# ConvNeXt V2 block, then fixed-point 3x3 depthwise convolution with power-of-two weights

A Trainium2 kernel in raw Bass, and a series of changes to it. Each change is traced through the code, then its result is given.

Stage a computes the 7x7 depthwise convolution as Toeplitz matmuls: the tensor engine transposes row pairs, multiplies float32r high and low parts, and transposes back, while the vector engine and GPSIMD keep running LayerNorm statistics over the 96 channels. A middle stage loops over 16 images in 7 chunks of 448 pixels: scaling by the broadcast inverse deviation, the up matmul, Gelu, GRN sums, the down matmul, the residual and a floor to fixed point. Stage c repeats the convolution scheme with a 3x3 kernel of signed powers of two. Two SBUF arenas are carved twice, once for the convolution stages and once for the middle stage, so their buffers share bytes. Every engine has its own program, and counting semaphores order all of them, with two-slot buffers indexed by parity.

## The inputs

The reference program's inputs, by name, type and shape:

~~~text
x: float32 [16, 96, 56, 56]
L0_conv_dw_w: float32 [96, 1, 7, 7]
L0_conv_dw_b: float32 [96]
L0_conv_ln_w: float32 [96]
L0_conv_ln_b: float32 [96]
L0_conv_w1: float32 [96, 384]
L0_conv_b1: float32 [384]
L0_conv_grn_gamma: float32 [384]
L0_conv_grn_beta: float32 [384]
L0_conv_w2: float32 [384, 96]
L0_conv_b2: float32 [96]
L1_conv_weight: float32 [96, 1, 3, 3]
L1_conv_bias: float32 [96]
~~~

## The kernel

This version passes the check below.

~~~python
from contextlib import ExitStack
import numpy as np
import concourse.bass as bass
from concourse import mybir
ALU = mybir.AluOpType
ACT = mybir.ActivationFunctionType
AX = mybir.AxisListType
F32 = mybir.dt.float32
F32R = mybir.dt.float32r
BF16 = mybir.dt.bfloat16
I32 = mybir.dt.int32
U32 = mybir.dt.uint32
NIMG, C, H, W = 16, 96, 56, 56
HID = 4 * C
HW = H * W
PAIR = 2 * W
NPAIR = H // 2
JP = NPAIR + 1
CB = 4
RUN = 4 * W
NRUN = H // 4
CR = CB * NRUN
CM = 2 * CR
NI2 = NIMG // 2
IG = 4
G = NIMG // IG
NBATCH = C // CB
NBODY = NBATCH // 2
HALO = 2
SLOTS = NPAIR + 2 * HALO
NPIX = NIMG * NPAIR
NCOL = NIMG * JP
LSTEP = 64
TW = 2 * LSTEP
LPAD = LSTEP
CH = 448
NCH = HW // CH
MT = HID // 128
FIX = 65536.0
AHEAD = ((0, 1), (2,), (3,), ())
LN_EPS = 1e-6
GRN_EPS = 1e-6
SQ_SPLIT = 4
SQ_WIDE = SQ_SPLIT * CH
Z_USES = ((NCH + 1) // 2, NCH // 2)
LEAD = 2
BLEAD = 1
def need(eng, sem, value):
    if isinstance(value, int) and value <= 0:
        return
    eng.wait_ge(sem, value)
def forwards(v, n):
    (part, (bank, _), (step, _)) = v.ap
    return bass.AP(tensor=v.tensor, offset=v.offset + LSTEP - 1,
                   ap=[part, [LSTEP, n], [bank, 2], [-1, W]])
def z_slot(p, t):
    return 2 * p + t % 2
def build(nc, x, dw_w, dw_b, ln_w, ln_b, w1, b1, grn_gamma, grn_beta, w2, b2, cw, cb, out):
    y_dram = nc.dram_tensor("y_scratch", (NIMG, C, H, W), F32)
    z_dram = nc.dram_tensor("z_scratch", (NIMG, C, H, W), F32)
    st_dram = nc.dram_tensor("stats_scratch", (2, NIMG, HW), F32)
    KA, KC = 4, 2
    lines_a = nc.dram_tensor("lines_a", (LPAD + C * TW * KA + TW + LPAD,), F32)
    lines_c = nc.dram_tensor("lines_c", (LPAD + C * TW * KC + TW + LPAD,), F32)
    with ExitStack() as ctx:
        def sb(name, shape, dt=F32):
            return ctx.enter_context(nc.sbuf_tensor(name, shape, dt))
        def sem(name):
            return ctx.enter_context(nc.semaphore(name))
        ident = sb("ident", [128, 128])
        ones = sb("ones", [128, 128])
        pick = sb("pick", [2, C], F32R)
        halves = sb("halves", [128, MT])
        bias_a = sb("bias_a", [TW, C])
        bias_c = sb("bias_c", [TW, C])
        rk = sb("rk", [TW, C])
        ck = sb("ck", [TW, C])
        w1h = sb("w1h", [C, HID], F32R)
        w1l = sb("w1l", [C, HID], F32R)
        b1t = sb("b1t", [128, MT])
        b1g = sb("b1g", [128, MT])
        w2r = sb("w2r", [128, MT, C])
        w2s = sb("w2s", [128, 2, MT, C])
        gam = sb("gam", [128, MT])
        bet = sb("bet", [128, MT])
        lnw = sb("lnw", [C, 1])
        lnb = sb("lnb", [C, 1])
        b2c = sb("b2c", [C, 1])
        cvec = sb("cvec", [C, 1])
        ss = sb("ss", [128, 2, MT, 2])
        ss3 = sb("ss3", [128, MT])
        gx = sb("gx", [128, MT])
        gsum = sb("gsum", [128, 1])
        gden = sb("gden", [128, 1])
        grec = sb("grec", [128, 1])
        gnx = sb("gnx", [128, MT])
        gsc = sb("gsc", [128, MT])
        ARENA, ARENA_R = 28672, 18816
        arena = sb("arena", [128, ARENA])
        arena_r = sb("arena_r", [128, ARENA_R], F32R)
        class Carve:
            def __init__(self, region, limit):
                self.region, self.limit, self.at = region, limit, 0
            def __call__(self, parts, *dims):
                size = int(np.prod(dims))
                v = self.region[0:parts, self.at:self.at + size]
                self.at += size
                assert self.at <= self.limit, self.at
                if len(dims) > 1:
                    names = "abcdef"[:len(dims)]
                    v = v.rearrange(f"p ({' '.join(names)}) -> p {' '.join(names)}",
                                    **{n: d for n, d in zip(names[1:], dims[1:])})
                return v
        conv, conv_r = Carve(arena, ARENA), Carve(arena_r, ARENA_R)
        xin = conv(CM, 2, NI2, RUN)
        toep = conv(PAIR, 2, CB, KA * TW)
        toep_h = conv_r(PAIR, 2, CB, KA * TW)
        toep_l = conv_r(PAIR, 2, CB, KA * TW)
        xt_h = conv_r(PAIR, 2, CB, SLOTS, NIMG)
        xt_l = conv_r(PAIR, 2, CB, SLOTS, NIMG)
        yt = conv(TW, 2, NI2, 2, 2, CB * NRUN)
        ost = conv(CM, 2, NI2, RUN)
        mean = conv(TW, NPIX)
        m2 = conv(TW, NPIX)
        dev = conv(TW, NPIX)
        dsq = conv(TW, 2, NPIX)
        rstd = conv(TW, NPIX)
        var = conv(TW, NPIX)
        root = conv(TW, NPIX)
        rstd_in = conv(TW, NPIX)
        res1 = conv(IG * NPAIR, G * PAIR)
        wa = conv(C, 49)
        wc = conv(C, 9)
        wc1 = conv(C, 9)
        wc2 = conv(C, 9)
        wc3 = conv(C, 9)
        la = conv(C, KA * TW)
        lc = conv(C, KC * TW)
        w1r = conv(C, HID)
        w1g = conv(C, HID)
        zrow = conv(1, TW + LPAD)
        bq = [conv(TW, C) for _ in range(3)]
        stb = conv_r(IG * NPAIR, 2, G * PAIR)
        mlp, mlp_r = Carve(arena, ARENA), Carve(arena_r, ARENA_R)
        yraw = mlp_r(C, 2, HW).bitcast(F32)
        rows = mlp_r(2, 2, HW)
        yh = mlp_r(C, HW)
        yl = mlp_r(C, HW)
        ct = mlp(C, 2, CH)
        xr = mlp(C, HW)
        hid = mlp(128, 2, MT, HW)
        vt = mlp(C, 2, CH)
        rt = mlp(C, 2, CH).bitcast(I32)
        dt = mlp(C, 2, CH)
        zt = mlp(C, 4, CH)
        sqd = mlp(128, SQ_WIDE // 2).bitcast(BF16)
        BANK = 512
        psum = ctx.enter_context(nc.psum_tensor("psum", [128, 8, BANK], F32))
        bank = [psum[:, i, :] for i in range(8)]
        p_in, p_conv = bank[0:2], bank[2:4]
        p_back = [psum[:, 4:6, :], psum[:, 6:8, :]]
        p_stat = psum[:, 0:2, :]
        p_h, p_rstd, p_o = bank[0:3], bank[3:5], bank[6:8]
        p_grn = [b[:, CH:CH + MT] for b in p_o]
        small_in = sem("small_in")
        dw_in = sem("dw_in")
        consts = sem("consts")
        prep = sem("prep")
        dve_chain = sem("dve_chain")
        halo = sem("halo")
        lines_made = sem("lines_made")
        lines_out = sem("lines_out")
        w1_made = sem("w1_made")
        b1_mm = sem("b1_mm")
        b1_made = sem("b1_made")
        stages = {k: {n: sem(f"{k}_{n}") for n in ("x0", "x1", "t0", "t1", "st0", "st1", "th", "tl", "tin", "xh", "xt",
                                                   "conv", "yt", "back", "out")} for k in "ac"}
        wel = sem("wel")
        m2_done = sem("m2_done")
        var_ready = sem("var_ready")
        root_ready = sem("root_ready")
        stat_in = sem("stat_in")
        stat_t = sem("stat_t")
        stat_split = sem("stat_split")
        stat_out = sem("stat_out")
        y_in = [sem("y_in0"), sem("y_in1")]
        x_in = [sem(f"x_in{t}") for t in range(NCH)]
        r_in = [sem("r_in0"), sem("r_in1")]
        bc_done = sem("bc_done")
        scale_done = sem("scale_done")
        yh_ready = sem("yh_ready")
        yn_ready = sem("yn_ready")
        xc_ready = sem("xc_ready")
        h_done = sem("h_done")
        gelu_done = sem("gelu_done")
        sq_act = sem("sq_act")
        ss_ready = sem("ss_ready")
        gx_ready = sem("gx_ready")
        gsum_done = sem("gsum_done")
        grn_step = sem("grn_step")
        w2_ready = sem("w2_ready")
        o_done = sem("o_done")
        v_ready = sem("v_ready")
        r_ready = sem("r_ready")
        d_ready = sem("d_ready")
        z_ready = sem("z_ready")
        z_out = [sem(f"z_out{i}") for i in range(4)]
        def tile_group(v, p, s, h):
            return v[:, p, :, HALO + h:HALO + NPAIR:2, IG * s:IG * s + IG].rearrange("p c m i -> p i c m")
        def bank_group(s, h):
            return p_in[s % 2][0:PAIR, IG * CR * h:IG * CR * (h + 1)].rearrange("p (i c m) -> p i c m", i=IG, c=CB)
        def rows_group(p, s):
            i = IG // 2 * s
            return ost[:, p, i:i + IG // 2, :].rearrange("p i (n r w) -> p (i n) r w", r=2, w=W)
        def bodies(eng, body, peeled=1):
            for it in range(peeled):
                body(it, it == 0, False)
            with eng.Fori(peeled, NBODY - 1) as it:
                body(it, False, False)
            body(NBODY - 1, False, True)
        def steps(eng, step):
            step(0, 0)
            step(1, 1)
            step(2, 0)
            with eng.Fori(1, (NIMG - 2) // 2) as q:
                step(2 * q + 1, 1)
                step(2 * q + 2, 0)
            step(NIMG - 1, 1)
            step(NIMG, 0)
        x_v = x.rearrange("b c h w -> b c (h w)")
        y_v = y_dram.ap().rearrange("b c h w -> b c (h w)")
        z_v = z_dram.ap().rearrange("b c h w -> b c (h w)")
        out_v = out.rearrange("b c h w -> b c (h w)")
        NSMALL = 11
        block = ctx.enter_context(nc.Block())
        @block.sync
        def _(sp):
            def load_rows(S, src, b, s):
                rows_of = src.rearrange("(i g) c (m t) -> g (c m) i t", g=2, t=RUN)
                for g in range(2):
                    sp.dma_start(xin[CR * g:CR * g + CR, s, :, :], rows_of[g][bass.ds(b * CR, CR)]).then_inc(S[f"x{s}"], 16)
            sp.dma_start(wa, dw_w.rearrange("c o h w -> c (o h w)")).then_inc(dw_in, 16)
            load_rows(stages["a"], x_v, 0, 0)
            for dst, src in ((wc, cw.rearrange("c o h w -> c (o h w)")),
                             (bias_a[:, :], dw_b.rearrange("(o c) -> o c", o=1).to_broadcast([TW, C])),
                             (bq[0], cb.rearrange("(o c) -> o c", o=1).to_broadcast([TW, C])),
                             (w1r, w1),
                             (b1t[:, :], b1.rearrange("(t p) -> p t", p=128)),
                             (w2r[:, :, :], w2.rearrange("(t p) c -> p t c", p=128)),
                             (gam[:, :], grn_gamma.rearrange("(t p) -> p t", p=128)),
                             (bet[:, :], grn_beta.rearrange("(t p) -> p t", p=128)),
                             (lnw[:, :], ln_w.rearrange("(p o) -> p o", o=1)),
                             (lnb[:, :], ln_b.rearrange("(p o) -> p o", o=1)),
                             (b2c[:, :], b2.rearrange("(p o) -> p o", o=1))):
                sp.dma_start(dst, src, allow_slow_non_contiguous=True).then_inc(small_in, 16)
            def store_lines(lines, made, kt):
                end = LPAD + C * TW * kt
                sp.dma_start(lines.ap()[LPAD:end].rearrange("(c n) -> c n", c=C), made).then_inc(lines_out, 16)
                sp.dma_start(lines.ap()[0:LPAD].rearrange("(o n) -> o n", o=1), zrow[:, 0:LPAD]).then_inc(lines_out, 16)
                sp.dma_start(lines.ap()[end:end + TW + LPAD].rearrange("(o n) -> o n", o=1), zrow).then_inc(lines_out, 16)
            sp.wait_ge(lines_made, 1)
            store_lines(lines_a, la, KA)
            sp.wait_ge(lines_out, 3 * 16)
            def load_tables(S, lines, kt, buf, b, s):
                for r in range(2):
                    shifted = bass.AP(tensor=lines, offset=b * (CB * kt * TW) + LPAD + r * LSTEP - (LSTEP - 1),
                                      ap=[[1, W], [kt * TW, CB], [1, kt * TW]])
                    sp.dma_start(buf[W * r:W * r + W, s, :, 0:kt * TW], shifted).then_inc(S[f"t{s}"], 16)
            def tables_a(b, s):
                need(sp, stages["a"]["tl"], CB * (b - 1))
                load_tables(stages["a"], lines_a, KA, toep, b, s)
            def tables_c(b, s):
                need(sp, stages["c"]["conv"], CB * (b - 1))
                load_tables(stages["c"], lines_c, KC, toep_h.bitcast(F32), b, s)
            def conv_transfers(S, src, dst, tables, ahead):
                runs_of = dst.rearrange("(i g) c (m t) -> g (c m) i t", g=2, t=RUN)
                def store(b, s):
                    sp.wait_ge(S["out"], G * b + G)
                    for g in range(2):
                        sp.dma_start(runs_of[g][bass.ds(b * CR, CR)], ost[CR * g:CR * g + CR, s, :, :]).then_inc(S[f"st{s}"], 16)
                def body(it, first, last):
                    for s in range(2):
                        b = 2 * it + s
                        if not (last and s == 1):
                            need(sp, S["tin"], G * b)
                            load_rows(S, src, b + 1, 1 - s)
                            if ahead:
                                tables(b + 1, 1 - s)
                        if not ahead:
                            tables(b, s)
                        if not (isinstance(b, int) and b < 3):
                            store(b - 3, 1 - s)
                bodies(sp, body, 2)
                for b in range(NBATCH - 3, NBATCH):
                    store(b, b % 2)
            tables_a(0, 0)
            conv_transfers(stages["a"], x_v, y_v, tables_a, True)
            sp.wait_ge(lines_made, 2)
            store_lines(lines_c, lc, KC)
            for s in range(2):
                sp.wait_ge(stages["a"][f"st{s}"], 32 * NBODY)
            sp.wait_ge(lines_out, 6 * 16)
            def load_y(i, p):
                need(sp, scale_done, NCH * (i - 1))
                sp.dma_start(yraw[:, p, :], y_v[i]).then_inc(y_in[p], 16)
            def load_stats(i, p):
                need(sp, bc_done, NCH * (i - 1))
                sp.dma_start(rows[:, p, :].bitcast(F32), st_dram.ap().rearrange("q i t -> i q t")[i]).then_inc(r_in[p], 16)
            def load_x(i, t):
                need(sp, v_ready, NCH * (i - 1) + t + 1)
                sp.dma_start(xr[:, CH * t:CH * t + CH], x_v[i][:, CH * t:CH * t + CH]).then_inc(x_in[t], 16)
            def store_z(i, p, t):
                sp.wait_ge(z_ready, NCH * i + t + 1)
                sp.dma_start(z_v[i][:, CH * t:CH * t + CH], zt[:, z_slot(p, t), :]).then_inc(z_out[z_slot(p, t)], 16)
            def step(i, p, more_y=True, more_x=True):
                if more_y:
                    load_y(i + 2, p)
                    load_stats(i + 2, p)
                for t in range(NCH):
                    store_z(i - 1, 1 - p, t)
                    if more_x:
                        load_x(i, t)
            load_y(0, 0)
            load_y(1, 1)
            sp.wait_ge(wel, 3 * C)
            for t in range(NCH):
                load_x(0, t)
            sp.wait_ge(stat_split, 1)
            sp.dma_start(st_dram.ap().rearrange("q (g i) (m t) -> (i m) (q g) t", i=IG, t=PAIR),
                         stb.rearrange("p q (g t) -> p (q g) t", g=G).bitcast(F32)).then_inc(stat_out, 16)
            sp.wait_ge(stat_out, 16)
            load_stats(0, 0)
            load_stats(1, 1)
            load_y(2, 0)
            load_stats(2, 0)
            step(1, 1)
            step(2, 0)
            with sp.Fori(1, (NIMG - 4) // 2) as q:
                step(2 * q + 1, 1)
                step(2 * q + 2, 0)
            step(NIMG - 3, 1)
            step(NIMG - 2, 0, more_y=False)
            step(NIMG - 1, 1, more_y=False)
            step(NIMG, 0, more_y=False, more_x=False)
            for k in range(4):
                sp.wait_ge(z_out[k], 16 * Z_USES[k % 2] * NIMG // 2)
            load_rows(stages["c"], z_v, 0, 0)
            sp.wait_ge(halo, 2)
            conv_transfers(stages["c"], z_v, out_v, tables_c, False)
            for s in range(2):
                sp.wait_ge(stages["c"][f"st{s}"], 32 * NBODY)
        @block.gpsimd
        def _(pool):
            pool.memset(ident[:, :], 0.0).then_inc(prep, 1)
            pool.iota(rk[:, :].bitcast(I32), pattern=[[1, C]], base=1, channel_multiplier=0).then_inc(prep, 1)
            pool.memset(ones[:, :], 1.0).then_inc(consts, 1)
            pool.memset(pick[:, :].bitcast(F32), 1.0).then_inc(consts, 1)
            pool.memset(halves[:, :], 0.5).then_inc(consts, 1)
            pool.wait_ge(prep, 2)
            pool.affine_select(out=ident[:, :], in_=ident[:, :], compare_op=ALU.not_equal, fill=1.0,
                               base=0, pattern=[[-1, 128]], channel_multiplier=1).then_inc(consts, 1)
            A = stages["a"]
            pool.wait_ge(halo, 1)
            def table_low(b, s, p):
                pool.wait_ge(A["th"], CB * b + s + 1)
                need(pool, A["conv"], CB * (b - 2) + s + 1)
                pool.tensor_tensor(toep_l[:, p, s, :], toep[:, p, s, :], toep_h[:, p, s, :].bitcast(F32), ALU.subtract).then_inc(A["tl"], 1)
            for s in range(CB):
                table_low(0, s, 0)
            def add(it, first, last):
                for k in range(2 * CB):
                    p, s = divmod(k, CB)
                    b = 2 * it + p
                    n = CB * b + s
                    if not (last and p == 1):
                        for q in AHEAD[s]:
                            table_low(b + 1, q, 1 - p)
                    pool.wait_ge(wel, 3 * n + 3)
                    need(pool, m2_done, n)
                    pool.tensor_tensor(m2, m2, dsq[:, k % 2, :], ALU.add).then_inc(m2_done, 1)
            bodies(pool, add)
            pool.wait_ge(stages["a"]["conv"], C)
            def low(i, p, t):
                n = NCH * i + t
                pool.wait_ge(yh_ready, n + 1)
                need(pool, h_done, MT * (n + 1 - NCH))
                pool.tensor_tensor(yl[:, CH * t:CH * t + CH], ct[:, (t + p) % 2, :], yh[:, CH * t:CH * t + CH].bitcast(F32),
                                   ALU.subtract).then_inc(yn_ready, 1)
            def step(i, p):
                fixed = isinstance(i, int)
                for t in range(NCH):
                    if t == NCH - 1 and not (fixed and i == NIMG):
                        pool.wait_ge(ss_ready, i + 1)
                        pool.tensor_tensor(gx[:, :], ss3[:, :], halves[:, :], ALU.pow).then_inc(gx_ready, 1)
                    if not (fixed and i >= NIMG - 1):
                        low(i + 1, 1 - p, t)
            for t in range(NCH):
                low(0, 0, t)
            steps(pool, step)
        @block.tensor
        def _(pe):
            pe.wait_ge(consts, 4)
            def bias_products():
                pe.wait_ge(small_in, 16 * NSMALL)
                pe.wait_ge(w1_made, 1)
                for t in range(MT):
                    nc.tensor.matmul(bank[6][:, t:t + 1], w1r[:, 128 * t:128 * t + 128], lnb[:, :], start=True, stop=True)
                nc.tensor.matmul(bank[6][0:C, LSTEP:LSTEP + HID], ones[0:C, 0:C], w1g, start=True, stop=True)
                for t in range(MT):
                    mm = nc.tensor.matmul(bank[7][0:C, 0:1], w2r[:, t, :], bet[:, t:t + 1], start=(t == 0), stop=(t == MT - 1))
                mm.then_inc(b1_mm, 1)
            def conv_stage(S, kt, slot0, parts, between=None):
                def tin(b, s, p):
                    n = G * b + s
                    if s == 0:
                        pe.wait_ge(S[f"x{p}"], 16 * (b - p) + 32)
                    need(pe, S["xt"], n - 1)
                    for h in range(2):
                        for i in range(IG // 2):
                            at = CM * (IG // 2 * h + i)
                            mm = nc.tensor.transpose(p_in[s % 2][0:PAIR, at:at + CM],
                                                     xin[:, p, IG // 2 * s + i, PAIR * h:PAIR * h + PAIR], ident[0:CM, 0:CM])
                    mm.then_inc(S["tin"], 1)
                def convolve(b, s, p, then_back):
                    n = CB * b + s
                    if s == 0:
                        if S is stages["a"]:
                            pe.wait_ge(S["tl"], CB * b + CB)
                        else:
                            pe.wait_ge(S[f"t{p}"], 16 * (b - p) + 32)
                        pe.wait_ge(S["xt"], G * b + G)
                    need(pe, S["yt"], n - 1)
                    todo = [(k, w, v) for k in range(kt) for w, v in parts]
                    for n, (k, w, v) in enumerate(todo):
                        if then_back and n == len(todo) - 1:
                            back_waits(b - 1, s)
                        mm = nc.tensor.matmul(p_conv[s % 2][:, 0:NCOL], w[:, p, s, TW * k:TW * k + TW],
                                              v[:, p, s, slot0 + k:slot0 + k + JP, :].rearrange("p j i -> p (j i)"),
                                              start=(n == 0), stop=(n == len(todo) - 1))
                    mm.then_inc(S["conv"], 1)
                def back_waits(b, s):
                    if s == 0:
                        pe.wait_ge(S["yt"], CB * b + CB)
                    need(pe, S["out"], G * b + s - 1)
                    if between and isinstance(b, int) and (b, s) == (0, 1):
                        pe.wait_ge(b1_made, 2)
                def back(b, s, p):
                    for n in range(IG):
                        i, h = divmod(n, 2)
                        i += IG // 2 * s
                        for r in range(2):
                            q = LSTEP * (1 - r)
                            mm = nc.tensor.transpose(p_back[s % 2][0:CM, 1 - r, LSTEP * n:LSTEP * n + LSTEP],
                                                     yt[q:q + LSTEP, p, i, (h + 1 - r) % 2].rearrange("p g m -> p (g m)"),
                                                     ident[q:q + LSTEP, q:q + LSTEP])
                    mm.then_inc(S["back"], 1)
                for s in range(G):
                    tin(0, s, 0)
                def body(it, first, last):
                    for p in range(2):
                        b = 2 * it + p
                        if between and first and p == 1:
                            between()
                        for s in range(G):
                            if not (last and p == 1):
                                for q in AHEAD[s]:
                                    tin(b + 1, q, 1 - p)
                            convolve(b, s, p, not (first and p == 0))
                            if not (first and p == 0):
                                back(b - 1, s, 1 - p)
                bodies(pe, body)
                for s in range(G):
                    back_waits(NBATCH - 1, s)
                    back(NBATCH - 1, s, 1)
            conv_stage(stages["a"], KA, 0, ((toep_h, xt_h), (toep_h, xt_l), (toep_l, xt_h)), bias_products)
            pe.wait_ge(stages["a"]["out"], C)
            pe.wait_ge(stat_in, 1)
            for g in range(G):
                for r in range(2):
                    a = LSTEP * (1 - r)
                    mm = nc.tensor.transpose(p_stat[0:IG * NPAIR, 1 - r, LSTEP * g:LSTEP * g + LSTEP],
                                             rstd_in[a:a + LSTEP, IG * NPAIR * g:IG * NPAIR * (g + 1)], ident[a:a + LSTEP, a:a + LSTEP])
            mm.then_inc(stat_t, 1)
            pe.wait_ge(stat_split, 1)
            def bcast(i, p, t):
                if t == 0:
                    pe.wait_ge(r_in[p], 8 * (i - p) + 16)
                need(pe, scale_done, NCH * i + t - 1)
                nc.tensor.matmul(p_rstd[(t + p) % 2][0:C, 0:CH], pick[:, :], rows[:, p, CH * t:CH * t + CH], start=True, stop=True).then_inc(bc_done, 1)
            def up(i, p, t):
                pe.wait_ge(yn_ready, NCH * i + t + 1)
                for m in range(MT):
                    need(pe, gelu_done, MT * (NCH * i + t) + m + 1 - MT)
                    w, cols = slice(128 * m, 128 * m + 128), slice(CH * t, CH * t + CH)
                    nc.tensor.matmul(p_h[m][:, 0:CH], w1h[:, w], yh[:, cols], start=True, stop=False)
                    nc.tensor.matmul(p_h[m][:, 0:CH], w1h[:, w], yl[:, cols], start=False, stop=False)
                    nc.tensor.matmul(p_h[m][:, 0:CH], w1l[:, w], yh[:, cols], start=False, stop=True).then_inc(h_done, 1)
            def down(i, p, t):
                if t == 0:
                    pe.wait_ge(w2_ready, i + 1)
                need(pe, v_ready, NCH * i + t - 1)
                k = (t + p) % 2
                for m in range(MT):
                    mm = nc.tensor.matmul(p_o[k][0:C, 0:CH], w2s[:, p, m, :], hid[:, p, m, CH * t:CH * t + CH],
                                          start=(m == 0), stop=(m == MT - 1))
                mm.then_inc(o_done, 1)
            def step(i, p):
                fixed = isinstance(i, int)
                head, tail = fixed and i == 0, fixed and i == NIMG
                ahead = not (fixed and i >= NIMG - 1)
                for t in range(NCH + LEAD):
                    if head and t < NCH - 1:
                        bcast(0, 0, t + 1)
                    if t < NCH and not tail:
                        up(i, p, t)
                    if t == 0 and not head:
                        pe.wait_ge(gx_ready, i)
                        need(pe, v_ready, NCH * (i - 1) - 1)
                        nc.tensor.matmul(p_grn[1 - p], ones[:, :], gx[:, :], start=True, stop=True).then_inc(gsum_done, 1)
                    if t >= LEAD and not head:
                        down(i - 1, 1 - p, t - LEAD)
                    if 0 <= t - BLEAD < NCH and ahead and not head:
                        bcast(i + 1, 1 - p, t - BLEAD)
                if head:
                    for t in range(NCH):
                        bcast(1, 1, t)
            bcast(0, 0, 0)
            steps(pe, step)
            pe.wait_ge(v_ready, NCH * NIMG)
            conv_stage(stages["c"], KC, 1, ((toep_h, xt_h), (toep_h, xt_l)))
        @block.scalar
        def _(act):
            act.wait_ge(small_in, 16 * NSMALL)
            act.wait_ge(halo, 1)
            def conv_stage(S, bias, scale, rows_too):
                def xt_copy(b, s, p):
                    act.wait_ge(S["tin"], G * b + s + 1)
                    if s == 0:
                        need(act, S["conv"], CB * (b - 1))
                    for h in range(2):
                        ins = nc.scalar.activation(tile_group(xt_h, p, s, h), bank_group(s, h), ACT.Identity)
                    ins.then_inc(S["xh"], 1)
                def yt_copy(b, s, p):
                    n = CB * b + s
                    act.wait_ge(S["conv"], n + 1)
                    if s == 0:
                        need(act, S["back"], G * (b - 1))
                    if S is stages["a"]:
                        need(act, wel, 3 * (n - 2 * CB) + 1)
                    cols = p_conv[s % 2][:, 0:NCOL].rearrange("p (j i g) -> p i g j", i=NI2, g=2)
                    to = yt[:, p].rearrange("p i q g (c m) -> p q i g c m", c=CB)[:, :, :, :, s, :]
                    for part, q, shift in ((slice(0, TW), 1, 0), (slice(0, LSTEP), 0, 0), (slice(LSTEP, TW), 0, 1)):
                        j = q + 2 * shift
                        ins = nc.scalar.activation(to[part, q], cols[part, :, :, j:j + 2 * NRUN - 1:2], ACT.Identity,
                                                   bias=bias[part, bass.ds(n, 1)], scale=scale)
                    ins.then_inc(S["yt"], 1)
                def out_copy(b, s, p):
                    act.wait_ge(S["back"], G * b + s + 1)
                    if s == 0:
                        need(act, S[f"st{p}"], 16 * (b - p))
                    nc.scalar.activation(rows_group(p, s), forwards(p_back[s % 2][0:CM], IG), ACT.Identity).then_inc(S["out"], 1)
                def table_high(b, s, p):
                    if s == 0:
                        act.wait_ge(S[f"t{p}"], 16 * (b - p) + 32)
                    need(act, S["conv"], CB * (b - 2) + s + 1)
                    nc.scalar.activation(toep_h[:, p, s, :], toep[:, p, s, :], ACT.Identity).then_inc(S["th"], 1)
                for s in range(G):
                    xt_copy(0, s, 0)
                if rows_too:
                    for s in range(CB):
                        table_high(0, s, 0)
                def body(it, first, last):
                    for p in range(2):
                        b = 2 * it + p
                        for s in range(G):
                            if not (last and p == 1):
                                for q in AHEAD[s]:
                                    xt_copy(b + 1, q, 1 - p)
                                    if rows_too:
                                        table_high(b + 1, q, 1 - p)
                            yt_copy(b, s, p)
                            if rows_too and not (first and p == 0):
                                out_copy(b - 1, s, 1 - p)
                bodies(act, body)
                if rows_too:
                    for s in range(G):
                        out_copy(NBATCH - 1, s, 1)
            conv_stage(stages["a"], bias_a, 1.0, True)
            def squares(i, p, m, part):
                t0, t1 = ((0, SQ_SPLIT), (SQ_SPLIT, NCH))[part]
                act.wait_ge(gelu_done, MT * (NCH * i + t1 - 1) + m + 1)
                need(act, sq_act, 2 * MT * i + MT * part + m)
                nc.scalar.activation(sqd[:, 0:CH * (t1 - t0)], hid[:, p, m, CH * t0:CH * t1], ACT.Square,
                                     accum_out=ss[:, p, m, part:part + 1]).then_inc(sq_act, 1)
            def with_constant(i, t):
                cols = slice(CH * t, CH * t + CH)
                act.wait_ge(x_in[t], 16 * i + 16)
                nc.scalar.activation(xr[:, cols], xr[:, cols], ACT.Identity, bias=cvec[:, 0:1], scale=FIX).then_inc(xc_ready, 1)
            act.wait_ge(var_ready, 1)
            nc.scalar.activation(root, var, ACT.Sqrt).then_inc(root_ready, 1)
            def step(i, p):
                fixed = isinstance(i, int)
                tail = fixed and i == NIMG
                need(act, o_done, NCH * (i - 1))
                for t in range(NCH):
                    if not (fixed and i == 0):
                        with_constant(i - 1, t)
                    if tail:
                        continue
                    for m in range(MT):
                        n = MT * (NCH * i + t) + m
                        act.wait_ge(h_done, n + 1)
                        nc.scalar.activation(hid[:, p, m, CH * t:CH * t + CH], p_h[m][:, 0:CH], ACT.Gelu, bias=b1g[:, m:m + 1]).then_inc(gelu_done, 1)
                    if SQ_SPLIT <= t:
                        squares(i, p, t - SQ_SPLIT, 0)
                if not tail:
                    for m in range(MT):
                        squares(i, p, m, 1)
            steps(act, step)
            act.wait_ge(halo, 2)
            conv_stage(stages["c"], bias_c, -1.0 / FIX, False)
        @block.vector
        def _(dve):
            chain = [0]
            def link(ins):
                chain[0] += 1
                ins.then_inc(dve_chain, 1)
                dve.wait_ge(dve_chain, chain[0])
            def clear_halos():
                for v in (xt_h, xt_l):
                    for slots in (slice(0, HALO), slice(HALO + NPAIR, SLOTS)):
                        ins = dve.memset(v[:, :, :, slots, :].bitcast(F32), 0.0)
                return ins
            link(clear_halos())
            dve.memset(mean, 0.0)
            dve.memset(m2, 0.0)
            dve.memset(la, 0.0)
            dve.memset(zrow, 0.0)
            link(dve.memset(lc, 0.0))
            dve.sem_inc(halo, 1)
            dve.wait_ge(prep, 2)
            link(dve.tensor_copy(ck[:, :], rk[:, :].bitcast(I32)))
            link(dve.reciprocal(rk[:, :], ck[:, :]))
            link(dve.tensor_scalar(ck[:, :], rk[:, :], -1.0, 1.0, ALU.mult, ALU.add))
            dve.wait_ge(dw_in, 16)
            for dy in range(7):
                for dx in range(7):
                    at = (dy + 1) * LSTEP + dx - 3
                    ins = dve.tensor_copy(la[:, at:at + 1], wa[:, 7 * dy + dx:7 * dy + dx + 1])
            link(ins)
            dve.sem_inc(lines_made, 1)
            def setup():
                dve.wait_ge(small_in, 16 * NSMALL)
                link(dve.tensor_scalar(wc1.bitcast(U32), wc.bitcast(U32), 0x7FFFFFFF, None, ALU.bitwise_and))
                link(dve.tensor_scalar(wc1, wc1, 2.0 ** -14, 1.0, ALU.max, ALU.min))
                link(dve.tensor_scalar(wc2.bitcast(U32), wc.bitcast(U32), 0x80000000, None, ALU.bitwise_and))
                link(dve.tensor_tensor(wc1.bitcast(U32), wc1.bitcast(U32), wc2.bitcast(U32), ALU.bitwise_or))
                link(dve.tensor_scalar(wc2, wc, 0.0, None, ALU.not_equal))
                link(dve.tensor_tensor(wc1, wc1, wc2, ALU.mult))
                link(dve.tensor_tensor(wc1, wc1, wc, ALU.subtract))
                link(dve.tensor_tensor(wc1, wc1, wc, ALU.add))
                link(dve.tensor_scalar(wc2, wc1, float(np.sqrt(2.0)), None, ALU.mult))
                link(dve.tensor_scalar(wc3.bitcast(U32), wc2.bitcast(U32), 0xFF800000, None, ALU.bitwise_and))
                link(dve.tensor_tensor(wc3, wc3, wc1, ALU.subtract))
                link(dve.tensor_tensor(wc3, wc3, wc1, ALU.add))
                for dy in range(3):
                    for dx in range(3):
                        at = (dy + 1) * LSTEP + dx - 1
                        ins = dve.tensor_copy(lc[:, at:at + 1], wc3[:, 3 * dy + dx:3 * dy + dx + 1])
                link(ins)
                dve.sem_inc(lines_made, 1)
                link(dve.tensor_scalar(bq[1], bq[0], FIX, FIX * 32767.0, ALU.mult, ALU.min))
                link(dve.tensor_scalar(bq[1], bq[1], -FIX * 32768.0, None, ALU.max))
                link(dve.tensor_copy(bq[2].bitcast(I32), bq[1]))
                link(dve.tensor_tensor(bq[1], bq[1], bq[2].bitcast(I32), ALU.subtract))
                link(dve.scalar_tensor_tensor(out=bq[1], in0=bq[1], scalar=0.0, in1=bq[2].bitcast(I32), op0=ALU.is_lt, op1=ALU.subtract))
                link(dve.scalar_tensor_tensor(out=bq[1], in0=bq[1], scalar=-1.0 / FIX, in1=bq[0], op0=ALU.mult, op1=ALU.subtract))
                link(dve.tensor_tensor(bias_c[:, :], bq[1], bq[0], ALU.add))
                dve.tensor_scalar(w1g, w1r, lnw[:, 0:1], None, ALU.mult).then_inc(w1_made, 1)
            def finish_setup():
                dve.wait_ge(b1_mm, 1)
                dve.tensor_tensor(b1g[:, :], bank[6][:, 0:MT], b1t[:, :], ALU.add)
                link(dve.scalar_tensor_tensor(out=w1g, in0=bank[6][0:C, LSTEP:LSTEP + HID], scalar=-1.0 / C, in1=w1g, op0=ALU.mult, op1=ALU.add))
                link(dve.tensor_copy(w1h[:, :], w1g))
                dve.tensor_tensor(w1l[:, :], w1g, w1h[:, :].bitcast(F32), ALU.subtract).then_inc(b1_made, 1)
                link(dve.tensor_tensor(cvec[:, :], bank[7][0:C, 0:1], b2c[:, :], ALU.add))
                dve.tensor_scalar(cvec[:, :], cvec[:, :], FIX, None, ALU.mult).then_inc(b1_made, 1)
            A = stages["a"]
            def runs(v):
                return v.rearrange("p (a m) -> p a m", m=NRUN)
            def low_part(S, b, s, p):
                n = G * b + s
                dve.wait_ge(S["xh"], n + 1)
                for h in range(2):
                    ins = dve.tensor_tensor(tile_group(xt_l, p, s, h), bank_group(s, h), tile_group(xt_h, p, s, h).bitcast(F32), ALU.subtract)
                ins.then_inc(S["xt"], 1)
            def conv_stage(S, update, first_thing=None, between=None):
                for s in range(G):
                    low_part(S, 0, s, 0)
                if first_thing:
                    first_thing()
                def body(it, first, last):
                    for p in range(2):
                        b = 2 * it + p
                        if between and first and p == 1:
                            between()
                        for s in range(G):
                            if not (last and p == 1):
                                for q in AHEAD[s]:
                                    low_part(S, b + 1, q, 1 - p)
                            update(b, s, p)
                bodies(dve, body)
            def update(b, s, p):
                n = CB * b + s
                dve.wait_ge(A["yt"], n + 1)
                need(dve, wel, 3 * n)
                dve.tensor_tensor(runs(dev), yt[:, p].rearrange("p i q g (c m) -> p (i q g) c m", c=CB)[:, :, s], runs(mean), ALU.subtract).then_inc(wel, 1)
                dve.wait_ge(wel, 3 * n + 1)
                dve.scalar_tensor_tensor(out=mean, in0=dev, scalar=rk[:, bass.ds(n, 1)], in1=mean, op0=ALU.mult, op1=ALU.add).then_inc(wel, 1)
                need(dve, m2_done, n - 1)
                dve.scalar_tensor_tensor(out=dsq[:, s % 2, :], in0=dev, scalar=ck[:, bass.ds(n, 1)], in1=dev, op0=ALU.mult, op1=ALU.mult).then_inc(wel, 1)
            conv_stage(A, update, setup, finish_setup)
            dve.wait_ge(wel, 3 * C)
            dve.wait_ge(m2_done, C)
            dve.tensor_scalar(var, m2, 1.0 / C, LN_EPS, ALU.mult, ALU.add).then_inc(var_ready, 1)
            def in_order(to, v):
                to = to.rearrange("p (i g m h) -> p h i g m", i=NI2, g=2, h=2)
                v = v.rearrange("p (i q g m) -> p q i g m", i=NI2, q=2, g=2)
                for second in range(2):
                    part = slice(LSTEP * second, LSTEP * second + LSTEP)
                    for h in range(2):
                        ins = dve.tensor_copy(to[part, h], v[part, (h + second) % 2])
                return ins
            dve.wait_ge(root_ready, 1)
            link(dve.reciprocal(rstd, root))
            link(dve.tensor_tensor(dsq[:, 0, :], rstd, rstd, ALU.mult))
            link(dve.tensor_tensor(dsq[:, 0, :], dsq[:, 0, :], var, ALU.mult))
            link(dve.tensor_scalar(dsq[:, 0, :], dsq[:, 0, :], -0.5, 1.5, ALU.mult, ALU.add))
            link(dve.tensor_tensor(rstd, rstd, dsq[:, 0, :], ALU.mult))
            in_order(rstd_in, rstd).then_inc(stat_in, 1)
            dve.wait_ge(stat_t, 1)
            link(dve.tensor_copy(res1.rearrange("p (g h w) -> p g h w", g=G, h=2), forwards(p_stat[0:IG * NPAIR], G)))
            link(dve.tensor_copy(stb[:, 0, :], res1))
            dve.tensor_tensor(stb[:, 1, :], res1, stb[:, 0, :].bitcast(F32), ALU.subtract).then_inc(stat_split, 1)
            def scale(i, p, t):
                dve.wait_ge(bc_done, NCH * i + t + 1)
                if t == 0:
                    dve.wait_ge(y_in[p], 8 * (i - p) + 16)
                need(dve, yn_ready, NCH * i + t - 1)
                k = (t + p) % 2
                dve.tensor_tensor(ct[:, k, :], yraw[:, p, CH * t:CH * t + CH], p_rstd[k][0:C, 0:CH], ALU.mult).then_inc(scale_done, 1)
            def high(i, p, t):
                dve.wait_ge(scale_done, NCH * i + t + 1)
                need(dve, h_done, MT * (NCH * (i - 1) + t + 1))
                dve.tensor_copy(yh[:, CH * t:CH * t + CH], ct[:, (t + p) % 2, :]).then_inc(yh_ready, 1)
            def normalise(i, p, t):
                for stage in (scale, high):
                    stage(i, p, t)
            def grn_sums(i, p):
                dve.wait_ge(sq_act, 2 * MT * (i + 1))
                dve.tensor_reduce(ss3[:, :], ss[:, p, :, :], AX.X, ALU.add).then_inc(ss_ready, 1)
            def grn_scale(i, p):
                n = 5 * i
                dve.wait_ge(gsum_done, i + 1)
                dve.tensor_reduce(gsum[:, :], p_grn[p], AX.X, ALU.add).then_inc(grn_step, 1)
                dve.wait_ge(grn_step, n + 1)
                dve.tensor_scalar(gden[:, :], gsum[:, :], 1.0 / HID, GRN_EPS, ALU.mult, ALU.add).then_inc(grn_step, 1)
                dve.wait_ge(grn_step, n + 2)
                dve.reciprocal(grec[:, :], gden[:, :]).then_inc(grn_step, 1)
                dve.wait_ge(grn_step, n + 3)
                dve.scalar_tensor_tensor(out=gnx[:, :], in0=gx[:, :], scalar=grec[:, 0:1], in1=gam[:, :], op0=ALU.mult, op1=ALU.mult).then_inc(grn_step, 1)
                dve.wait_ge(grn_step, n + 4)
                dve.tensor_scalar(gsc[:, :], gnx[:, :], FIX, FIX, ALU.mult, ALU.add).then_inc(grn_step, 1)
                dve.wait_ge(grn_step, n + 5)
                for m in range(MT):
                    ins = dve.tensor_scalar(w2s[:, p, m, :], w2r[:, m, :], gsc[:, m:m + 1], None, ALU.mult)
                ins.then_inc(w2_ready, 1)
            def residual(i, p, t):
                n = NCH * i + t
                dve.wait_ge(o_done, n + 1)
                dve.wait_ge(xc_ready, n + 1)
                dve.tensor_tensor(vt[:, (t + p) % 2, :], xr[:, CH * t:CH * t + CH], p_o[(t + p) % 2][0:C, 0:CH], ALU.add).then_inc(v_ready, 1)
            def nearest(i, p, t):
                k = (t + p) % 2
                dve.wait_ge(v_ready, NCH * i + t + 1)
                dve.tensor_scalar(rt[:, k, :], vt[:, k, :], -FIX * 32768.0, FIX * 32767.0, ALU.max, ALU.min).then_inc(r_ready, 1)
            def above(i, p, t):
                k = (t + p) % 2
                dve.wait_ge(r_ready, NCH * i + t + 1)
                dve.tensor_tensor(dt[:, k, :], vt[:, k, :], rt[:, k, :], ALU.subtract).then_inc(d_ready, 1)
            def floor_of(i, p, t):
                k = (t + p) % 2
                dve.wait_ge(d_ready, NCH * i + t + 1)
                need(dve, z_out[z_slot(p, t)], 8 * Z_USES[t % 2] * (i - p) + 16 * (t // 2))
                dve.scalar_tensor_tensor(out=zt[:, z_slot(p, t), :], in0=dt[:, k, :], scalar=0.0, in1=rt[:, k, :],
                                         op0=ALU.is_lt, op1=ALU.subtract).then_inc(z_ready, 1)
            def step(i, p):
                fixed = isinstance(i, int)
                head, tail = fixed and i == 0, fixed and i == NIMG
                ahead = not (fixed and i >= NIMG - 1)
                if head:
                    for t in range(1, NCH):
                        normalise(0, 0, t)
                    for t in range(NCH):
                        if t == NCH - 1:
                            grn_sums(i, p)
                        normalise(1, 1, t)
                    return
                grn_scale(i - 1, 1 - p)
                if not (fixed and i == 1):
                    for stage in (residual, nearest, above, floor_of):
                        stage(i - 2, p, NCH - 1)
                for t in range(NCH):
                    if t == NCH - 1 and not tail:
                        grn_sums(i, p)
                    for norm, rnd in ((scale, residual), (high, nearest), (None, above), (None, floor_of)):
                        if norm and ahead:
                            norm(i + 1, 1 - p, t)
                        if t > 0:
                            rnd(i - 1, 1 - p, t - 1)
                if tail:
                    for stage in (residual, nearest, above, floor_of):
                        stage(i - 1, 1 - p, NCH - 1)
            normalise(0, 0, 0)
            steps(dve, step)
            dve.wait_ge(z_ready, NCH * NIMG)
            dve.wait_ge(sq_act, 2 * MT * NIMG)
            link(clear_halos())
            dve.sem_inc(halo, 1)
            S = stages["c"]
            def out_copy(b, s, p):
                dve.wait_ge(S["back"], G * b + s + 1)
                if s == 0:
                    need(dve, S[f"st{p}"], 16 * (b - p))
                dve.tensor_copy(rows_group(p, s), forwards(p_back[s % 2][0:CM], IG)).then_inc(S["out"], 1)
            def last_batch(b, s, p):
                if not (isinstance(b, int) and b == 0):
                    out_copy(b - 1, s, 1 - p)
            conv_stage(S, last_batch)
            for s in range(G):
                out_copy(NBATCH - 1, s, 1)
_INS = ["x", "L0_conv_dw_w", "L0_conv_dw_b", "L0_conv_ln_w", "L0_conv_ln_b", "L0_conv_w1", "L0_conv_b1",
        "L0_conv_grn_gamma", "L0_conv_grn_beta", "L0_conv_w2", "L0_conv_b2", "L1_conv_weight", "L1_conv_bias"]
def kernel(**inputs):
    import numpy as _np
    import concourse.bacc as _bacc
    from concourse import mybir as _mybir
    from concourse.bass_utils import run_bass_kernel_spmd as _run
    nc = _bacc.Bacc("TRN2", target_bir_lowering=False, num_devices=1)
    arrays, args = {}, []
    for name in _INS:
        a = _np.ascontiguousarray(inputs[name])
        arrays[f"in_{name}_dram"] = a
        args.append(nc.dram_tensor(f"in_{name}_dram", a.shape, _mybir.dt.from_np(a.dtype), kind="ExternalInput").ap())
    args.append(nc.dram_tensor("out_0_dram", (NIMG, C, H, W), F32, kind="ExternalOutput").ap())
    build(nc, *args)
    r = _run(nc, [arrays], core_ids=[0])
    return r.results[0]["out_0_dram"]
~~~

## The check

Each version is built for the chip and then run in the instruction-level simulator with its race detector on. The run must end, and the outputs must be finite and agree with the reference within bounds. A version can fail by a data race (a PSUM bank conflict among them), a semaphore race, a deadlock, NaN or inf, wrong values, a read of memory that it has not written, or a refusal by the build. The simulator fills memory that was never written with NaN and refuses most reads of bytes that still belong to an earlier tile.

## Change 1, to the kernel above

~~~diff
--- before.py
+++ after.py
@@ -69,7 +69,7 @@
             return ctx.enter_context(nc.semaphore(name))
         ident = sb("ident", [128, 128])
         ones = sb("ones", [128, 128])
-        pick = sb("pick", [2, C], F32R)
+        pick = sb("pick", [C + 2, C], F32R)
         halves = sb("halves", [128, MT])
         bias_a = sb("bias_a", [TW, C])
         bias_c = sb("bias_c", [TW, C])
@@ -142,8 +142,8 @@
         bq = [conv(TW, C) for _ in range(3)]
         stb = conv_r(IG * NPAIR, 2, G * PAIR)
         mlp, mlp_r = Carve(arena, ARENA), Carve(arena_r, ARENA_R)
-        yraw = mlp_r(C, 2, HW).bitcast(F32)
-        rows = mlp_r(2, 2, HW)
+        ywide = mlp_r(C + 2, 2, HW)
+        yraw, rows = ywide[0:C].bitcast(F32), ywide[C:C + 2].bitcast(F32)
         yh = mlp_r(C, HW)
         yl = mlp_r(C, HW)
         ct = mlp(C, 2, CH)
@@ -304,8 +304,8 @@
                 need(sp, scale_done, NCH * (i - 1))
                 sp.dma_start(yraw[:, p, :], y_v[i]).then_inc(y_in[p], 16)
             def load_stats(i, p):
-                need(sp, bc_done, NCH * (i - 1))
-                sp.dma_start(rows[:, p, :].bitcast(F32), st_dram.ap().rearrange("q i t -> i q t")[i]).then_inc(r_in[p], 16)
+                need(sp, scale_done, NCH * (i - 1))
+                sp.dma_start(rows[:, p, :], st_dram.ap().rearrange("q i t -> i q t")[i]).then_inc(r_in[p], 16)
             def load_x(i, t):
                 need(sp, v_ready, NCH * (i - 1) + t + 1)
                 sp.dma_start(xr[:, CH * t:CH * t + CH], x_v[i][:, CH * t:CH * t + CH]).then_inc(x_in[t], 16)
@@ -321,16 +321,11 @@
                     if more_x:
                         load_x(i, t)
             load_y(0, 0)
+            sp.wait_ge(r_in[0], 16)
+            sp.wait_ge(r_in[1], 16)
             load_y(1, 1)
-            sp.wait_ge(wel, 3 * C)
             for t in range(NCH):
                 load_x(0, t)
-            sp.wait_ge(stat_split, 1)
-            sp.dma_start(st_dram.ap().rearrange("q (g i) (m t) -> (i m) (q g) t", i=IG, t=PAIR),
-                         stb.rearrange("p q (g t) -> p (q g) t", g=G).bitcast(F32)).then_inc(stat_out, 16)
-            sp.wait_ge(stat_out, 16)
-            load_stats(0, 0)
-            load_stats(1, 1)
             load_y(2, 0)
             load_stats(2, 0)
             step(1, 1)
@@ -354,11 +349,14 @@
             pool.memset(ident[:, :], 0.0).then_inc(prep, 1)
             pool.iota(rk[:, :].bitcast(I32), pattern=[[1, C]], base=1, channel_multiplier=0).then_inc(prep, 1)
             pool.memset(ones[:, :], 1.0).then_inc(consts, 1)
-            pool.memset(pick[:, :].bitcast(F32), 1.0).then_inc(consts, 1)
-            pool.memset(halves[:, :], 0.5).then_inc(consts, 1)
-            pool.wait_ge(prep, 2)
+            pool.memset(pick[:, :].bitcast(F32), 0.0).then_inc(prep, 1)
+            pool.memset(halves[:, :], 0.5).then_inc(prep, 1)
+            pool.wait_ge(prep, 4)
             pool.affine_select(out=ident[:, :], in_=ident[:, :], compare_op=ALU.not_equal, fill=1.0,
                                base=0, pattern=[[-1, 128]], channel_multiplier=1).then_inc(consts, 1)
+            pool.wait_ge(consts, 2)
+            pool.memset(pick[C:C + 2, :].bitcast(F32), 1.0).then_inc(consts, 1)
+            pool.wait_ge(consts, 3)
             A = stages["a"]
             pool.wait_ge(halo, 1)
             def table_low(b, s, p):
@@ -399,7 +397,7 @@
             steps(pool, step)
         @block.tensor
         def _(pe):
-            pe.wait_ge(consts, 4)
+            pe.wait_ge(consts, 3)
             def bias_products():
                 pe.wait_ge(small_in, 16 * NSMALL)
                 pe.wait_ge(w1_made, 1)
@@ -485,8 +483,9 @@
             def bcast(i, p, t):
                 if t == 0:
                     pe.wait_ge(r_in[p], 8 * (i - p) + 16)
+                    pe.wait_ge(y_in[p], 8 * (i - p) + 16)
                 need(pe, scale_done, NCH * i + t - 1)
-                nc.tensor.matmul(p_rstd[(t + p) % 2][0:C, 0:CH], pick[:, :], rows[:, p, CH * t:CH * t + CH], start=True, stop=True).then_inc(bc_done, 1)
+                nc.tensor.matmul(p_rstd[(t + p) % 2][0:C, 0:CH], pick[:, :], ywide[:, p, CH * t:CH * t + CH], start=True, stop=True).then_inc(bc_done, 1)
             def up(i, p, t):
                 pe.wait_ge(yn_ready, NCH * i + t + 1)
                 for m in range(MT):
@@ -598,6 +597,12 @@
                 nc.scalar.activation(xr[:, cols], xr[:, cols], ACT.Identity, bias=cvec[:, 0:1], scale=FIX).then_inc(xc_ready, 1)
             act.wait_ge(var_ready, 1)
             nc.scalar.activation(root, var, ACT.Sqrt).then_inc(root_ready, 1)
+            act.wait_ge(stat_split, 1)
+            act.dma_start(st_dram.ap().rearrange("q (g i) (m t) -> (i m) (q g) t", i=IG, t=PAIR),
+                          stb.rearrange("p q (g t) -> p (q g) t", g=G).bitcast(F32)).then_inc(stat_out, 16)
+            act.wait_ge(stat_out, 16)
+            for p in range(2):
+                act.dma_start(rows[:, p, :], st_dram.ap().rearrange("q i t -> i q t")[p]).then_inc(r_in[p], 16)
             def step(i, p):
                 fixed = isinstance(i, int)
                 tail = fixed and i == NIMG
~~~

The statistics rows move into partitions C to C+1 of a shared buffer ywide, which bcast contracts whole against a pick that is zero elsewhere, and the first statistics transfers move to the scalar queue. Two things are to be checked: whether all C+2 rows of a ywide slot have landed and stay unchanged while bcast reads them, and whether dve.wait_ge(prep, 2) proves that the iota into rk has finished.

`load_y` fills `ywide[0:C]`; the scalar queue, then `load_stats`, fill `ywide[C:C + 2]`. At `t == 0`, `bcast` waits for `r_in[p]` and `y_in[p]` at `8 * (i - p) + 16`, which counts 16 for every transfer into that slot up to image i. All 98 rows have then landed, and the zeros in `pick` cancel the y rows. Both reloads need `scale_done` at 7(i - 1), the seven `scale` calls of image i - 2, and each of those waited for its `bc_done`. The first fills follow stage a's last matmul: sync waits for `st0` and `st1` at 384, and `stat_split` follows the tensor engine's wait for `out` at 96.

`prep` is raised by the `ident` memset, the iota, the `pick` memset and the `halves` memset, in that order. The Trainium skill, "GPSIMD Engine Reference", says that a core begins its next share only after its current one, and that an instruction completes when all eight cores are done. Neither the `pick` nor the `halves` memset can complete before the iota, so a value of 2 includes the iota.

Verdict: it passes the check.

Result: the version passed the check.

## Change 2, on top of change 1

~~~diff
--- before.py
+++ after.py
@@ -321,9 +321,8 @@
                     if more_x:
                         load_x(i, t)
             load_y(0, 0)
-            sp.wait_ge(r_in[0], 16)
-            sp.wait_ge(r_in[1], 16)
             load_y(1, 1)
+            sp.wait_ge(wel, 3 * C)
             for t in range(NCH):
                 load_x(0, t)
             load_y(2, 0)
~~~

The sync queue no longer waits on r_in before load_y(1, 1), and waits on wel before the first load_x calls instead. Two things are to be checked: whether the bytes of ywide slot 1 have no outstanding toep_h or toep_l access when load_y(1, 1) is issued, and whether load_stats(2, 0) and load_stats(3, 1) are ordered after the scalar queue's increments of the same r_in semaphores.

Slot 1 of `ywide` covers columns 3136 to 6271 of `arena_r`: the end of `toep_h` and the first 2176 columns of `toep_l`. Before `load_y(0, 0)` sync has waited for `st0` and `st1` at `32 * NBODY`, 384 each, which is every store of the 24 batches. The last store waited for `out` at 96, that copy for `back` at 96, the transpose for `yt` at 96, and that copy for `conv` at 96. Each `convolve` batch had waited for its `tl`, and `table_low` for `th`. Every table write and read is therefore over when `load_y(1, 1)` is issued. The `wel` wait needs 3 increments for each of 96 channels, none of which depends on a later sync transfer.

`load_stats(2, 0)` needs `scale_done` at 7. Those calls waited for `bc_done`, and `bcast(0, 0, 0)` waited for `r_in[0]` at 16. `load_stats(3, 1)` needs 14, which includes image 1, whose first `bcast` waited for `r_in[1]` at 16. Each scalar transfer has thus added its full 16 before sync adds to the same semaphore.

Verdict: it passes the check.

Result: the version passed the check.

## Change 3, on top of change 2

~~~diff
--- before.py
+++ after.py
@@ -351,11 +351,9 @@
             pool.memset(pick[:, :].bitcast(F32), 0.0).then_inc(prep, 1)
             pool.memset(halves[:, :], 0.5).then_inc(prep, 1)
             pool.wait_ge(prep, 4)
+            pool.memset(pick[C:C + 2, :].bitcast(F32), 1.0).then_inc(consts, 1)
             pool.affine_select(out=ident[:, :], in_=ident[:, :], compare_op=ALU.not_equal, fill=1.0,
                                base=0, pattern=[[-1, 128]], channel_multiplier=1).then_inc(consts, 1)
-            pool.wait_ge(consts, 2)
-            pool.memset(pick[C:C + 2, :].bitcast(F32), 1.0).then_inc(consts, 1)
-            pool.wait_ge(consts, 3)
             A = stages["a"]
             pool.wait_ge(halo, 1)
             def table_low(b, s, p):
~~~

The memset of ones into pick[C:C + 2] moves ahead of the affine_select on ident, and the two GPSIMD waits on consts are removed. Two things are to be checked: whether prep at 4 proves that the zero memset of pick has finished before its last two rows are rewritten, and whether consts at 3 still tells the tensor engine that ones, pick and ident are all complete.

Exactly four Pool instructions raise `prep`: the memsets of `ident`, `pick` and `halves`, and the iota. `pool.wait_ge(prep, 4)` needs all four, so the zeros are in `pick` before its last two rows are rewritten. `consts` gets one increment each from `ones`, the `pick` rows and the `affine_select`, so the tensor engine's wait for 3 still covers all three.

What decides is the pair of lines after the `prep` wait, between which no wait stands. Pool cores are counted from an instruction's own first partition. The memset of `pick[C:C + 2, :]` starts at partition 96, so core 0 writes in partitions 96-111; the `affine_select` starts at 0, so core 6 writes that group. The Trainium skill, "GPSIMD Engine Reference", states that consecutive Pool instructions are no barrier between cores. Core 6 has no rows in the memset and can enter the `affine_select` while core 0 is still writing. The bytes differ, but two cores writing one group of 16 partitions together can corrupt data or hang Pool on the chip. This unordered pair is a data race.

Verdict: it fails with a data race.

Result: the version failed with a data race.

~~~text
RaceCondition: Serialization hazard (Pool instruction with Q7 core 0 writing SBUF partitions 96-111 then Pool instruction with Q7 core 6 writing SBUF partitions 96-111): the earlier instruction is Pool instruction #11 and engine Pool is only synchronized with Pool instructions through #10 when the current instruction issues; two Q7 cores both reading, or both writing, the same 16 SBUF partitions at the same time can corrupt data and hang the Pool engine (seen on trn2 hardware). Make the Pool engine wait for the earlier instruction's completion before it issues the current one.
Earlier instruction:
I-806 :  PL Memset wait:S[prep]>=4 out=[dt.float32@pick_set+9216:[[96, 2], [1, 96]]] mode=Const constant=1065353216  update:S[consts]++1
Current instruction:
[cut]
~~~

## Change 4, on top of change 1

~~~diff
--- before.py
+++ after.py
@@ -206,9 +206,9 @@
         z_ready = sem("z_ready")
         z_out = [sem(f"z_out{i}") for i in range(4)]
         def tile_group(v, p, s, h):
-            return v[:, p, :, HALO + h:HALO + NPAIR:2, IG * s:IG * s + IG].rearrange("p c m i -> p i c m")
+            return v[:, p, :, HALO + h:HALO + NPAIR:2, IG * s:IG * s + IG]
         def bank_group(s, h):
-            return p_in[s % 2][0:PAIR, IG * CR * h:IG * CR * (h + 1)].rearrange("p (i c m) -> p i c m", i=IG, c=CB)
+            return p_in[s % 2][0:PAIR, IG * CR * h:IG * CR * (h + 1)].rearrange("p (i c m) -> p c m i", i=IG, c=CB)
         def rows_group(p, s):
             i = IG // 2 * s
             return ost[:, p, i:i + IG // 2, :].rearrange("p i (n r w) -> p (i n) r w", r=2, w=W)
~~~

Both helpers for the transposed input, tile_group and bank_group, now walk their elements in the order c, m, i instead of i, c, m. Two things are to be checked: whether each element of bank_group still meets the same element of tile_group in xt_copy and low_part, and whether the reordered access patterns, strided in PSUM, are ones that the scalar and vector instructions accept.

`tin` puts image 4s + i, channel c and run m in column 224h + 56i + 14c + m of its bank. Splitting those 224 columns as `(i c m)` gives steps 56, 14 and 1, so element (c, m, i) of `bank_group` is exactly that column. Element (c, m, i) of `tile_group` is channel c, slot 2 + h + 2m, image 4s + i. Both walk 4 by 14 by 4 with c outermost and i innermost. `xt_copy` uses the helpers for both operands and `low_part` for all three, so each value meets its own place.

Each pattern has the partition dimension and three free ones, with steps 14, 1, 56 in PSUM and 512, 32, 1 in SBUF; `tensor_tensor` takes three free dimensions per operand. The Trainium skill, "PSUM — Partial Sum Buffer", lets both engines read at any multiple of the element size and gives a vector instruction one PSUM tensor input. All elements are 4-byte, and only `bank_group` is in PSUM. The two halves fill 448 of a bank's 512 columns, so the `tin`, `xh` and `xt` waits guard the same banks.

Verdict: it passes the check.

Result: the version passed the check.

## Change 5, on top of change 1

~~~diff
--- before.py
+++ after.py
@@ -61,7 +61,7 @@
     st_dram = nc.dram_tensor("stats_scratch", (2, NIMG, HW), F32)
     KA, KC = 4, 2
     lines_a = nc.dram_tensor("lines_a", (LPAD + C * TW * KA + TW + LPAD,), F32)
-    lines_c = nc.dram_tensor("lines_c", (LPAD + C * TW * KC + TW + LPAD,), F32)
+    lines_c = nc.dram_tensor("lines_c", (LPAD + C * TW * KC + TW + LPAD,), BF16)
     with ExitStack() as ctx:
         def sb(name, shape, dt=F32):
             return ctx.enter_context(nc.sbuf_tensor(name, shape, dt))
@@ -138,9 +138,11 @@
         lc = conv(C, KC * TW)
         w1r = conv(C, HID)
         w1g = conv(C, HID)
+        lcb = conv(C, KC * TW // 2).bitcast(BF16)
         zrow = conv(1, TW + LPAD)
         bq = [conv(TW, C) for _ in range(3)]
         stb = conv_r(IG * NPAIR, 2, G * PAIR)
+        toep_b = toep[:, 0, 0:2].rearrange("p c n -> p (c n)").bitcast(BF16).rearrange("p (s c n) -> p s c n", s=2, c=CB)
         mlp, mlp_r = Carve(arena, ARENA), Carve(arena_r, ARENA_R)
         ywide = mlp_r(C + 2, 2, HW)
         yraw, rows = ywide[0:C].bitcast(F32), ywide[C:C + 2].bitcast(F32)
@@ -176,6 +178,7 @@
         stages = {k: {n: sem(f"{k}_{n}") for n in ("x0", "x1", "t0", "t1", "st0", "st1", "th", "tl", "tin", "xh", "xt",
                                                    "conv", "yt", "back", "out")} for k in "ac"}
         wel = sem("wel")
+        tables_turn = sem("tables_turn")
         m2_done = sem("m2_done")
         var_ready = sem("var_ready")
         root_ready = sem("root_ready")
@@ -253,13 +256,13 @@
                              (lnb[:, :], ln_b.rearrange("(p o) -> p o", o=1)),
                              (b2c[:, :], b2.rearrange("(p o) -> p o", o=1))):
                 sp.dma_start(dst, src, allow_slow_non_contiguous=True).then_inc(small_in, 16)
-            def store_lines(lines, made, kt):
+            def store_lines(lines, made, zrow, kt):
                 end = LPAD + C * TW * kt
                 sp.dma_start(lines.ap()[LPAD:end].rearrange("(c n) -> c n", c=C), made).then_inc(lines_out, 16)
                 sp.dma_start(lines.ap()[0:LPAD].rearrange("(o n) -> o n", o=1), zrow[:, 0:LPAD]).then_inc(lines_out, 16)
                 sp.dma_start(lines.ap()[end:end + TW + LPAD].rearrange("(o n) -> o n", o=1), zrow).then_inc(lines_out, 16)
             sp.wait_ge(lines_made, 1)
-            store_lines(lines_a, la, KA)
+            store_lines(lines_a, la, zrow, KA)
             sp.wait_ge(lines_out, 3 * 16)
             def load_tables(S, lines, kt, buf, b, s):
                 for r in range(2):
@@ -270,8 +273,8 @@
                 need(sp, stages["a"]["tl"], CB * (b - 1))
                 load_tables(stages["a"], lines_a, KA, toep, b, s)
             def tables_c(b, s):
-                need(sp, stages["c"]["conv"], CB * (b - 1))
-                load_tables(stages["c"], lines_c, KC, toep_h.bitcast(F32), b, s)
+                need(sp, stages["c"]["th"], b - 1)
+                load_tables(stages["c"], lines_c, KC, toep_b, b, s)
             def conv_transfers(S, src, dst, tables, ahead):
                 runs_of = dst.rearrange("(i g) c (m t) -> g (c m) i t", g=2, t=RUN)
                 def store(b, s):
@@ -296,7 +299,7 @@
             tables_a(0, 0)
             conv_transfers(stages["a"], x_v, y_v, tables_a, True)
             sp.wait_ge(lines_made, 2)
-            store_lines(lines_c, lc, KC)
+            store_lines(lines_c, lcb, zrow.bitcast(BF16)[:, 0:TW + LPAD], KC)
             for s in range(2):
                 sp.wait_ge(stages["a"][f"st{s}"], 32 * NBODY)
             sp.wait_ge(lines_out, 6 * 16)
@@ -395,6 +398,16 @@
             for t in range(NCH):
                 low(0, 0, t)
             steps(pool, step)
+            S = stages["c"]
+            def tables(it, first, last):
+                for p in range(2):
+                    b = 2 * it + p
+                    pool.wait_ge(S[f"t{p}"], 16 * (b - p) + 32)
+                    need(pool, S["conv"], CB * (b - 1))
+                    pool.sem_inc(tables_turn, 1)
+                    pool.wait_ge(halo, 2)
+                    pool.tensor_copy(toep_h[:, p, :, 0:KC * TW], toep_b[:, p]).then_inc(S["th"], 1)
+            bodies(pool, tables)
         @block.tensor
         def _(pe):
             pe.wait_ge(consts, 3)
@@ -425,7 +438,7 @@
                         if S is stages["a"]:
                             pe.wait_ge(S["tl"], CB * b + CB)
                         else:
-                            pe.wait_ge(S[f"t{p}"], 16 * (b - p) + 32)
+                            pe.wait_ge(S["th"], b + 1)
                         pe.wait_ge(S["xt"], G * b + G)
                     need(pe, S["yt"], n - 1)
                     todo = [(k, w, v) for k in range(kt) for w, v in parts]
@@ -673,7 +686,7 @@
                         at = (dy + 1) * LSTEP + dx - 1
                         ins = dve.tensor_copy(lc[:, at:at + 1], wc3[:, 3 * dy + dx:3 * dy + dx + 1])
                 link(ins)
-                dve.sem_inc(lines_made, 1)
+                dve.tensor_copy(lcb, lc).then_inc(lines_made, 1)
                 link(dve.tensor_scalar(bq[1], bq[0], FIX, FIX * 32767.0, ALU.mult, ALU.min))
                 link(dve.tensor_scalar(bq[1], bq[1], -FIX * 32768.0, None, ALU.max))
                 link(dve.tensor_copy(bq[2].bitcast(I32), bq[1]))
~~~

The second convolution's line table is kept in BF16, loaded into toep_b inside toep, and widened into toep_h by a GPSIMD copy that signals th. Two things are to be checked: whether every tap of wc3 passes through lcb and lines_c without loss, and whether every write to toep_b and toep_h follows the last access to the bytes it replaces, those of xr, hid and ywide included.

The mask `0xFF800000` leaves `wc3` a sign and an exponent, so each tap is a signed power of two or zero. `wc1` lies within a factor of two of that power, so subtracting it and adding it back is exact. BF16 keeps the sign and all eight exponent bits, so the copy into `lcb`, the BF16 transfers and the widening copy lose nothing. `lines_made` reaches 2 on the `lcb` copy itself, after `link(ins)` has completed `lc`.

`toep_b` occupies arena columns 3584 to 4607, shared with `xr` up to 4031 and with `hid` after it. Sync waits for `halo` at 2 first, which the vector engine gives after `z_ready` at 112 and `sq_act` at 96; these follow the last residual, `down` and squares. Pool also waits for `halo` at 2 before writing `toep_h` over `ywide`, whose last `scale` had waited for its `bcast`. For reuse, table load b waits for `th` at b - 1, the copy of batch b - 2; copy b waits for `conv` at 4(b - 1), that batch's matmuls; and `convolve` waits for `th` at b + 1. Nothing waits on `tables_turn`.

Verdict: it passes the check.

Result: the version passed the check.
